# Reordering the side jobs of a pipelined two-layer graph attention kernel and reassigning them to the three shared PSUM banks

A Trainium2 kernel in raw Bass, reviewed for correctness before it was run.

## The reference

~~~python
import numpy as np
import jax
import jax.numpy as jnp
def _softmax(x, axis=-1):
    return jax.nn.softmax(x, axis=axis)
def _gelu(x):
    return jax.nn.gelu(x, approximate=True)
def _silu(x):
    return jax.nn.silu(x)
def _sigmoid(x):
    return jax.nn.sigmoid(x)
def _layernorm(x, axis=-1, eps=1e-05):
    m = jnp.mean(x, axis=axis, keepdims=True)
    v = jnp.var(x, axis=axis, keepdims=True)
    return (x - m) / jnp.sqrt(v + eps)
def _scatter_add(tgt, idx, src, axis=0):
    return tgt.at[idx].add(src)
def _segment_sum(src, seg, n):
    return jax.ops.segment_sum(src, seg, n)
kernel_name = 'mk_adj_preln_d2_adj_r2_a4334b'
def setup_inputs(seed: int=0):
    np.random.seed(seed)
    _w = jnp.asarray
    def _rec_inputs():
        import jax
        import jax.numpy as jnp
        _gk = jax.random.key(seed)
        x = -0.0005207 + 1.001 * jax.random.normal(jax.random.fold_in(_gk, 1), (32, 256, 256), jnp.float32)
        _a = jax.random.bernoulli(jax.random.fold_in(_gk, 2), 0.0078125, (32, 256, 256))
        _a = jnp.logical_or(_a, jnp.swapaxes(_a, -1, -2))
        _a = jnp.logical_or(_a, jnp.eye(256, dtype=bool))
        adj = _a
        return (x, adj)
    x, adj = _rec_inputs()
    def _L0_gnn_setup():
        import jax, jax.numpy as jnp
        import numpy as np
        EMB = 256
        HEADS = 8
        HEAD_DIM = 64
        INNER = HEADS * HEAD_DIM
        B, S = (2, 1024)
        SCALE = HEAD_DIM ** (-0.5)
        MIN_SCORE = -1000000000.0
        LN_EPS = 1e-05
        key = jax.random.key(seed)
        ks = jax.random.split(key, 6)
        x = jax.random.normal(ks[0], (B, S, EMB), dtype=jnp.float32)
        graph_mask = jax.random.uniform(ks[1], (B, S, S)) < 0.05
        gamma = jnp.ones((EMB,), jnp.float32)
        beta = jnp.zeros((EMB,), jnp.float32)
        w_qkv = jax.random.normal(ks[2], (3 * INNER, EMB), jnp.float32) * EMB ** (-0.5)
        w_out = jax.random.normal(ks[3], (EMB, INNER), jnp.float32) * INNER ** (-0.5)
        b_out = jnp.zeros((EMB,), jnp.float32)
        return {'x': x, 'graph_mask': graph_mask, 'gamma': gamma, 'beta': beta, 'w_qkv': w_qkv, 'w_out': w_out, 'b_out': b_out}
    _L0_gnn_all = _L0_gnn_setup()
    _L0_gnn_in = {k: v for k, v in _L0_gnn_all.items() if k in ('gamma', 'beta', 'w_qkv', 'w_out', 'b_out')}
    del _L0_gnn_all
    def _L1_gnn_setup():
        import jax, jax.numpy as jnp
        import numpy as np
        QUERY_DIM = 256
        HEADS = 4
        DIM_HEAD = 64
        INNER = HEADS * DIM_HEAD
        B, N = (4, 1024)
        key = jax.random.key(seed)
        ks = jax.random.split(key, 6)
        s = 1.0 / np.sqrt(QUERY_DIM)
        x = jax.random.normal(ks[0], (B, N, QUERY_DIM), dtype=jnp.float32)
        adjacency_mask = jax.random.randint(ks[1], (B, N, N), 0, 2) > 0
        Wq = jax.random.normal(ks[2], (QUERY_DIM, INNER), dtype=jnp.float32) * s
        Wk = jax.random.normal(ks[3], (QUERY_DIM, INNER), dtype=jnp.float32) * s
        Wv = jax.random.normal(ks[4], (QUERY_DIM, INNER), dtype=jnp.float32) * s
        Wo = jax.random.normal(ks[5], (INNER, QUERY_DIM), dtype=jnp.float32) * (1.0 / np.sqrt(INNER))
        bo = jnp.zeros((QUERY_DIM,), dtype=jnp.float32)
        return {'x': x, 'adjacency_mask': adjacency_mask, 'Wq': Wq, 'Wk': Wk, 'Wv': Wv, 'Wo': Wo, 'bo': bo}
    _L1_gnn_all = _L1_gnn_setup()
    _L1_gnn_in = {k: v for k, v in _L1_gnn_all.items() if k in ('Wq', 'Wk', 'Wv', 'Wo', 'bo')}
    del _L1_gnn_all
    return {'x': x, 'adj': adj, 'L0_gnn_gamma': _L0_gnn_in['gamma'], 'L0_gnn_beta': _L0_gnn_in['beta'], 'L0_gnn_w_qkv': _L0_gnn_in['w_qkv'], 'L0_gnn_w_out': _L0_gnn_in['w_out'], 'L0_gnn_b_out': _L0_gnn_in['b_out'], 'L1_gnn_Wq': _L1_gnn_in['Wq'], 'L1_gnn_Wk': _L1_gnn_in['Wk'], 'L1_gnn_Wv': _L1_gnn_in['Wv'], 'L1_gnn_Wo': _L1_gnn_in['Wo'], 'L1_gnn_bo': _L1_gnn_in['bo']}
def reference(x, adj, L0_gnn_gamma, L0_gnn_beta, L0_gnn_w_qkv, L0_gnn_w_out, L0_gnn_b_out, L1_gnn_Wq, L1_gnn_Wk, L1_gnn_Wv, L1_gnn_Wo, L1_gnn_bo):
    import jax
    import jax.numpy as jnp
    def _L0_gnn_ref(x, graph_mask, gamma, beta, w_qkv, w_out, b_out):
        import jax, jax.numpy as jnp
        import numpy as np
        EMB = 256
        HEADS = 8
        HEAD_DIM = 64
        INNER = HEADS * HEAD_DIM
        B, S = (2, 1024)
        SCALE = HEAD_DIM ** (-0.5)
        MIN_SCORE = -1000000000.0
        LN_EPS = 1e-05
        bsz, seq_len, _ = x.shape
        mu = jnp.mean(x, axis=-1, keepdims=True)
        var = jnp.mean(jnp.square(x - mu), axis=-1, keepdims=True)
        h = (x - mu) * jax.lax.rsqrt(var + LN_EPS) * gamma + beta
        qkv = h @ w_qkv.T
        q, k, v = jnp.split(qkv, 3, axis=-1)
        q = q.reshape(bsz, seq_len, HEADS, HEAD_DIM)
        k = k.reshape(bsz, seq_len, HEADS, HEAD_DIM)
        v = v.reshape(bsz, seq_len, HEADS, HEAD_DIM)
        scores = jnp.einsum('bihd,bjhd->bhij', q, k) * SCALE
        eye = jnp.eye(seq_len, dtype=bool)[None]
        mask = graph_mask | eye
        scores = jnp.where(mask[:, None], scores, MIN_SCORE)
        probs = jax.nn.softmax(scores, axis=-1)
        out = jnp.einsum('bhij,bjhd->bihd', probs, v)
        out = out.reshape(bsz, seq_len, INNER)
        return out @ w_out.T + b_out
    def _L1_gnn_ref(x, adjacency_mask, Wq, Wk, Wv, Wo, bo):
        import jax, jax.numpy as jnp
        import numpy as np
        QUERY_DIM = 256
        HEADS = 4
        DIM_HEAD = 64
        INNER = HEADS * DIM_HEAD
        B, N = (4, 1024)
        scale = DIM_HEAD ** (-0.5)
        def split_heads(t):
            b, n, _ = t.shape
            return t.reshape(b, n, HEADS, DIM_HEAD).transpose(0, 2, 1, 3)
        q = split_heads(x @ Wq)
        k = split_heads(x @ Wk)
        v = split_heads(x @ Wv)
        sim = jnp.einsum('bhid,bhjd->bhij', q, k) * scale
        neg = -jnp.finfo(sim.dtype).max
        sim = jnp.where(adjacency_mask[:, None, :, :], sim, neg)
        attn = jax.nn.softmax(sim, axis=-1)
        out = jnp.einsum('bhij,bhjd->bhid', attn, v)
        out = out.transpose(0, 2, 1, 3).reshape(x.shape[0], x.shape[1], INNER)
        return out @ Wo + bo
    h = jnp.maximum(_layernorm(x, axis=-1), 0.0)
    x = x + _L0_gnn_ref(h, adj, L0_gnn_gamma, L0_gnn_beta, L0_gnn_w_qkv, L0_gnn_w_out, L0_gnn_b_out)
    h = jnp.maximum(_layernorm(x, axis=-1), 0.0)
    x = x + _L1_gnn_ref(h, adj, L1_gnn_Wq, L1_gnn_Wk, L1_gnn_Wv, L1_gnn_Wo, L1_gnn_bo)
    return x
_drawn_inputs = setup_inputs
def setup_inputs(seed=0):
    import zlib
    import numpy as np
    out = dict(_drawn_inputs(seed))
    spreads = {'L0_gnn_gamma': (1.0, 0.2),
     'L0_gnn_beta': (0.0, 0.1),
     'L0_gnn_b_out': (0.0, 0.1),
     'L1_gnn_bo': (0.0, 0.1)}
    factors = {}
    for name, (base, spread) in spreads.items():
        noise = np.random.default_rng([zlib.crc32(name.encode()), seed]).standard_normal(out[name].shape)
        drawn = base * np.exp(spread * noise) if base else spread * noise
        out[name] = jnp.asarray(drawn.astype(out[name].dtype))
    for name, factor in factors.items():
        out[name] = (out[name] * factor).astype(out[name].dtype)
    return out
~~~

## The kernel before

This version passed the check below.

Parts that the change does not touch are left out, as marked.

~~~python
from contextlib import ExitStack
import concourse.bass as bass
from concourse import mybir
ALU = mybir.AluOpType
ACT = mybir.ActivationFunctionType
F32 = mybir.dt.float32
F32R = mybir.dt.float32r
BF16 = mybir.dt.bfloat16
U8 = mybir.dt.uint8
P = 128
HEAD = 64
PAIR = 2 * HEAD
EPS = 1e-5
MASKED = -3.0e38
LOWEST = -3.4e38
def graph_attention(nc, x, adj, w0, wo0, w1, wo1, gamma, beta, bias0, bias1, out):
    G, N, D = x.shape
    T = N // P
    K = D // P
    assert T == 2 and K == 2
    INNER0 = w0.shape[1] // 3
    INNER1 = w1.shape[1] // 3
    PAIRS0 = INNER0 // PAIR
    PAIRS1 = INNER1 // PAIR
    STEPS = PAIRS0 + PAIRS1
    SCALE = HEAD ** -0.5
    FIRST_TURN, LAST_TURN = -2, G + 1
    FULL_FIRST, FULL_LAST = 3, G - 4
    LOOPS = (FULL_LAST - FULL_FIRST + 1) // 2
    def exists(g):
        return 0 <= g < G
    def clamp(g):
        return min(max(g, 0), G)
    def step_exists(n, s):
        return exists(n) if s < PAIRS0 else exists(n - 1)
    def pairs_before(n, s):
        return (PAIRS0 * clamp(n) + PAIRS1 * clamp(n - 1) + (min(s, PAIRS0) if exists(n) else 0)
                + (max(s - PAIRS0, 0) if exists(n - 1) else 0))
    JOBS = {
        ("qk0", 0): (0, 1), ("qk0", 1): (1, 1), ("turn1", 0): (2, -1), ("out1", 0): (0, -2),
        ("qk1", 0): (1, -1), ("qk0", 2): (2, 1), ("v1", 0): (0, -1), ("qk0", 3): (1, 1),
        ("qk1", 1): (2, -1), ("turn0", 0): (0, 2), ("v0", 0): (1, 1), ("v0", 1): (0, 1), ("out0", 0): (2, 0),
    }
    EARLY = [[("qk0", 0)], [("turn1", 0), ("out1", 0)], [("qk0", 2)], [("qk0", 3)],
             [("turn0", 0), ("v0", 0)], [("out0", 0)]]
    LATE = [[("qk0", 1)], [("qk1", 0)], [("v1", 0)], [("qk1", 1)], [("v0", 1)], []]
    assert [j for s in range(STEPS) for j in EARLY[s] + LATE[s]] == list(JOBS)
    BANKS = 3
    SPLIT = ("qk0", "qk1", "turn0", "turn1")
    def job_exists(n, job):
        return exists(n + JOBS[job][1])
    def bank_jobs_before(n, job):
        bank, total = JOBS[job][0], 0
        for other, (b, shift) in JOBS.items():
            if b == bank:
                total += clamp(n + shift)
        for other in JOBS:
            if other == job:
                return total
            if JOBS[other][0] == bank and job_exists(n, other):
                total += 1
    def bank_jobs_through(n, job):
        return bank_jobs_before(n, job) + job_exists(n, job)
    def splits_before(n, job):
        total = sum(clamp(n + shift) for (name, _), (_, shift) in JOBS.items() if name in SPLIT)
        for other in JOBS:
            if other == job:
                return total
            if other[0] in SPLIT and job_exists(n, other):
                total += 1
    class Turn:
        def __init__(self, first, register=None):
            self.first, self.register = first, register
        def graph(self, shift):
            g = self.first + shift
            return g if self.register is None else self.register * 2 + g
        def rows(self, array, shift):
            g = self.first + shift
            return array[g] if self.register is None else array[g:][self.register * 2]
        def has(self, shift):
            return exists(self.first + shift)
    def after(turn, f):
        a = f(turn.first)
        if turn.register is None:
            return a
        assert a > 0
        per_pass = f(turn.first + 2) - a
        for m in range(turn.first, FULL_LAST - 1, 2):
            assert f(m + 2) - f(m) == per_pass
        return turn.register * per_pass + a
    def past(turn, f):
        if turn.register is None and f(turn.first) <= 0:
            return None
        return after(turn, f)
    def graphs(turn, shift):
        return after(turn, lambda n: clamp(n + shift + 1))
    def filled(turn, job):
        return after(turn, lambda n: bank_jobs_before(n, job) + 1)
    def drained(turn, job, later=0):
        return after(turn, lambda n: bank_jobs_through(n - later, job))
    def run(eng, one_turn):
        for n in range(FIRST_TURN, FULL_FIRST):
            one_turn(Turn(n))
        with eng.Fori(0, LOOPS) as i:
            one_turn(Turn(FULL_FIRST, i))
            one_turn(Turn(FULL_FIRST + 1, i))
        for n in range(FULL_LAST + 1, LAST_TURN + 1):
            one_turn(Turn(n))
    x_d = x.rearrange("g (t p) d -> g p t d", p=P)
    adj_d = adj.rearrange("g (t p) m -> g p t m", p=P)
    out_d = out.rearrange("g (t p) d -> g p t d", p=P)
    with ExitStack() as ctx:
        def sb(name, shape, dt=F32):
            return ctx.enter_context(nc.sbuf_tensor(name, shape, dt))
        def bank(name):
            return ctx.enter_context(nc.psum_tensor(name, [P, 512], F32))
        def sem(name):
            return ctx.enter_context(nc.semaphore(name))
        W0, WO0 = 0, K * 3 * INNER0
        W1 = WO0 + PAIRS0 * D
        WO1 = W1 + K * 3 * INNER1
        WEND = WO1 + PAIRS1 * D
        weights = sb("weights", [P, WEND])
        weights_hi = sb("weights_hi", [P, WEND], F32R)
        weights_lo = sb("weights_lo", [P, WEND], F32R)
        def weight_views(tile):
            return (tile[:, W0:WO0].rearrange("p (k c) -> p k c", k=K),
                    tile[:, WO0:W1].rearrange("p (k c) -> p k c", k=PAIRS0),
                    tile[:, W1:WO1].rearrange("p (k c) -> p k c", k=K),
                    tile[:, WO1:WEND].rearrange("p (k c) -> p k c", k=PAIRS1))
        w0_raw, wo0_raw, w1_raw, wo1_raw = weight_views(weights)
        w0_hi, wo0_hi, w1_hi, wo1_hi = weight_views(weights_hi)
        w0_lo, wo0_lo, w1_lo, wo1_lo = weight_views(weights_lo)
        identity = sb("identity", [P, P])
        off_diagonal = sb("off_diagonal", [P, T, N], BF16)
        gamma_col = sb("gamma_col", [P, K])
        beta_col = sb("beta_col", [P, K])
        bias0_rows = sb("bias0_rows", [P, T, D])
        bias1_rows = sb("bias1_rows", [P, T, D])
        minus_half = sb("minus_half", [P, T])
        carrier = sb("carrier", [P, STEPS + 3])
        x_in = sb("x_in", [P, T, D])
        relu_x = sb("relu_x", [P, T, D])
        h0 = sb("h0", [P, T, D])
        x_mid = sb("x_mid", [P, T, D])
        h1 = sb("h1", [P, T, D])
        stats = sb("stats", [P, 3, T, 6])
        moments = sb("moments", [P, 3, T, 2])
        eps_term = sb("eps_term", [P, 4, T])
        eps_tile = sb("eps_tile", [P, T])
        ln_scale = sb("ln_scale", [P, 2, T])
        x_again = sb("x_again", [P, T, D])
        residual0 = sb("residual0", [P, T, D])
        residual1 = sb("residual1", [P, T, D])
        y = sb("y", [P, T, D])
        adj0 = sb("adj0", [P, T, N], U8)
        adj1 = sb("adj1", [P, T, N], U8)
        mask_new = sb("mask_new", [P, T, N], BF16)
        mask0 = sb("mask0", [P, T, N], BF16)
        mask1 = sb("mask1", [P, T, N], BF16)
        h0T = sb("h0T", [P, K, N])
        h0T_hi = sb("h0T_hi", [P, 2, K, N], F32R)
        h0T_lo = sb("h0T_lo", [P, 2, K, N], F32R)
        h1T_hi = sb("h1T_hi", [P, K, N], F32R)
        h1T_lo = sb("h1T_lo", [P, K, N], F32R)
        qk0_hi = sb("qk0_hi", [P, 2, PAIRS0, 2 * N], F32R)
        qk0_lo = sb("qk0_lo", [P, 2, PAIRS0, 2 * N], F32R)
        qk1_hi = sb("qk1_hi", [P, PAIRS1, 2 * N], F32R)
        qk1_lo = sb("qk1_lo", [P, PAIRS1, 2 * N], F32R)
        values0 = sb("values0", [P, 2, T, INNER0])
        values1 = sb("values1", [P, T, INNER1])
        masked = sb("masked", [P, 2, 2, T, N])
        maxima = sb("maxima", [P, 2, 2, T])
        shift = sb("shift", [P, 2, 2, T])
        probs = sb("probs", [P, 2, 2, T, N])
        sums = sb("sums", [P, 2, 2, T])
        inverse = sb("inverse", [P, 2, 2, T])
        probsT = sb("probsT", [P, 2, 2, T, N])
        attn0_hi = sb("attn0_hi", [P, PAIRS0, N], F32R)
        attn0_lo = sb("attn0_lo", [P, PAIRS0, N], F32R)
        attn1_hi = sb("attn1_hi", [P, PAIRS1, N], F32R)
        attn1_lo = sb("attn1_lo", [P, PAIRS1, N], F32R)
        scores = [bank("scores_even"), bank("scores_odd")]
        turned = [bank("turned_even"), bank("turned_odd")]
        attended = bank("attended")
        jobs = [bank(f"jobs{b}") for b in range(BANKS)]
        w_loaded = [sem(f"w_loaded{c}") for c in range(4)]
        small_loaded = sem("small_loaded")
        x_loaded = sem("x_loaded")
        x_again_loaded = sem("x_again_loaded")
        adj0_loaded = sem("adj0_loaded")
        adj1_loaded = sem("adj1_loaded")
        y_stored = sem("y_stored")
        cleared = sem("cleared")
        constants = sem("constants")
        w_high = sem("w_high")
        w_low = sem("w_low")
        x_stats = sem("x_stats")
        x_moments = sem("x_moments")
        relu_written = sem("relu_written")
        relu_stats = sem("relu_stats")
        relu_moments = sem("relu_moments")
        eps0_written = sem("eps0_written")
        eps_squared_written = sem("eps_squared_written")
        var0_written = sem("var0_written")
        scale0_written = sem("scale0_written")
        h0_written = sem("h0_written")
        mid_stats = sem("mid_stats")
        mid_moments = sem("mid_moments")
        eps1_written = sem("eps1_written")
        scale1_written = sem("scale1_written")
        h1_written = sem("h1_written")
        residual0_written = sem("residual0_written")
        residual1_written = sem("residual1_written")
        mask_new_written = sem("mask_new_written")
        mask0_written = sem("mask0_written")
        mask1_written = sem("mask1_written")
        h0T_low = sem("h0T_low")
        high_written = sem("high_written")
        job_done = [sem(f"job_done{b}") for b in range(BANKS)]
        job_drained = [sem(f"job_drained{b}") for b in range(BANKS)]
        scores_done = sem("scores_done")
        scores_taken = sem("scores_taken")
        maxima_written = sem("maxima_written")
        shift_written = sem("shift_written")
        exps_written = sem("exps_written")
        inverse_written = sem("inverse_written")
        probs_written = sem("probs_written")
        turned_done = sem("turned_done")
        probsT_written = sem("probsT_written")
        attended_done = sem("attended_done")
        attn_high = sem("attn_high")
        attn_low = sem("attn_low")
        block = ctx.enter_context(nc.Block())
        def step_before(n, s):
            return (n, s - 1) if s else (n - 1, STEPS - 1)
        def has_step(turn, s):
            return step_exists(turn.first, s)
        def has_step_before(turn, s):
            return step_exists(*step_before(turn.first, s))
        @block.sync
        def _(sp):
            def load_weights():
                for c, (tile, source) in enumerate(((w0_raw, w0), (wo0_raw, wo0), (w1_raw, w1), (wo1_raw, wo1))):
                    sp.dma_start(tile, source.rearrange("(k p) c -> p k c", p=P)).then_inc(w_loaded[c], 16)
            def one_turn(turn):
# ... lines 247 to 258 left out
                if turn.has(-2):
                    sp.wait_ge(job_drained[JOBS["out1", 0][0]], drained(turn, ("out1", 0)))
                    sp.dma_start(turn.rows(out_d, -2), y[:, :, :]).then_inc(y_stored, 16)
            run(sp, one_turn)
            sp.wait_ge(y_stored, 16 * G)
        @block.gpsimd
        def _(pool):
# ... lines 266 to 302 left out
            def one_turn(turn):
                for s in range(STEPS):
                    if s == 0 and turn.has(-1):
                        scale1(turn)
                    if s == 2 and turn.has(-1):
                        old = past(turn, lambda n: bank_jobs_through(n, ("out1", 0)))
                        if old is not None:
                            pool.wait_ge(job_drained[JOBS["out1", 0][0]], old)
                        pool.wait_ge(job_drained[JOBS["out0", 0][0]], drained(turn, ("out0", 0), later=1))
                        pool.tensor_tensor(residual1[:, :, :], x_mid[:, :, :], bias1_rows[:, :, :],
                                           ALU.add).then_inc(residual1_written, 1)
                    if s == 3 and turn.has(0):
                        pool.wait_ge(x_again_loaded, 16 * graphs(turn, 0))
                        old = past(turn, lambda n: bank_jobs_through(n - 1, ("out0", 0)))
                        if old is not None:
                            pool.wait_ge(job_drained[JOBS["out0", 0][0]], old)
                        pool.tensor_tensor(residual0[:, :, :], x_again[:, :, :], bias0_rows[:, :, :],
                                           ALU.add).then_inc(residual0_written, 1)
# ... lines 321 to 327 left out
        def _(act):
# ... lines 329 to 357 left out
            def job(turn, j):
# ... lines 359 to 361 left out
                if not turn.has(g_shift):
                    return
                if name == "qk0":
                    act.wait_ge(job_done[b], filled(turn, j))
                    act.activation(qk0_hi[:, even, p, :], jobs[b][:, :], ACT.Copy).then_inc(high_written, 1)
                elif name == "qk1":
                    act.wait_ge(job_done[b], filled(turn, j))
                    act.activation(qk1_hi[:, p, :], jobs[b][:, :], ACT.Copy).then_inc(high_written, 1)
                elif name == "turn1":
                    act.wait_ge(job_done[b], filled(turn, j))
                    act.activation(h1T_hi[:, :, :], jobs[b][:, :].rearrange("p (k n) -> p k n", k=K),
                                   ACT.Relu).then_inc(high_written, 1)
                elif name == "turn0":
                    act.wait_ge(job_drained[b], drained(turn, j))
                    act.activation(h0T_hi[:, even, :, :], h0T[:, :, :], ACT.Copy).then_inc(high_written, 1)
                elif name == "v0":
                    act.wait_ge(job_done[b], filled(turn, j))
                    act.activation(values0[:, even, p, :], jobs[b][:, :], ACT.Copy)\
                       .then_inc(job_drained[b], 1)
                elif name == "v1":
                    act.wait_ge(job_done[b], filled(turn, j))
                    act.activation(values1[:, :, :], jobs[b][:, :].rearrange("p (t c) -> p t c", t=T),
                                   ACT.Copy).then_inc(job_drained[b], 1)
            def one_turn(turn):
# ... lines 386 to 395 left out
                for s in range(STEPS):
                    if has_step_before(turn, s):
                        copy_turned(turn, s)
                    if has_step(turn, s):
                        exps(turn, s, 0)
                    for j in EARLY[s]:
                        job(turn, j)
                    if has_step(turn, s):
                        exps(turn, s, 1)
                    if has_step_before(turn, s):
                        attended_high(turn, s)
                    for j in LATE[s]:
                        job(turn, j)
            run(act, one_turn)
        @block.vector
        def _(dve):
# ... lines 412 to 492 left out
            def norm1_moments(turn):
                dve.wait_ge(job_drained[JOBS["out0", 0][0]], drained(turn, ("out0", 0), later=1))
                find_moments(x_mid, 2, mid_stats, mid_moments, turn, -1)
            def norm1_apply(turn):
# ... lines 497 to 501 left out
            def job(turn, j):
# ... lines 503 to 505 left out
                if not turn.has(g_shift):
                    return
                if name == "qk0":
                    dve.wait_ge(high_written, after(turn, lambda n: splits_before(n, j) + 1))
                    dve.tensor_tensor(qk0_lo[:, even, p, :], jobs[b][:, :], qk0_hi[:, even, p, :].bitcast(F32),
                                      ALU.subtract).then_inc(job_drained[b], 1)
                elif name == "qk1":
                    dve.wait_ge(high_written, after(turn, lambda n: splits_before(n, j) + 1))
                    dve.tensor_tensor(qk1_lo[:, p, :], jobs[b][:, :], qk1_hi[:, p, :].bitcast(F32),
                                      ALU.subtract).then_inc(job_drained[b], 1)
                elif name == "turn1":
                    dve.wait_ge(high_written, after(turn, lambda n: splits_before(n, j) + 1))
                    dve.scalar_tensor_tensor(out=h1T_lo[:, :, :].rearrange("p k n -> p (k n)"), in0=jobs[b][:, :],
                                             scalar=0.0, in1=h1T_hi[:, :, :].rearrange("p k n -> p (k n)").bitcast(F32),
                                             op0=ALU.max, op1=ALU.subtract).then_inc(job_drained[b], 1)
                elif name == "turn0":
                    dve.wait_ge(job_done[b], filled(turn, j))
                    for k in range(K):
                        last = dve.tensor_scalar(h0T[:, k, :], jobs[b][:, k * N:(k + 1) * N], gamma_col[:, k:k + 1],
                                                 beta_col[:, k:k + 1], ALU.mult, ALU.add)
                    last.then_inc(job_drained[b], 1)
                elif name == "out0":
                    dve.wait_ge(job_done[b], filled(turn, j))
                    dve.wait_ge(residual0_written, graphs(turn, 0))
# ... lines 530 to 532 left out
                    dve.tensor_tensor(x_mid[:, :, :], jobs[b][:, :].rearrange("p (t d) -> p t d", t=T),
                                      residual0[:, :, :], ALU.add).then_inc(job_drained[b], 1)
                elif name == "out1":
                    dve.wait_ge(job_done[b], filled(turn, j))
                    dve.wait_ge(residual1_written, graphs(turn, -2))
# ... lines 538 to 542 left out
            def h0_low(turn):
                dve.wait_ge(high_written, after(turn, lambda n: splits_before(n, ("turn0", 0)) + 1))
                even = turn.first % 2
                dve.tensor_tensor(h0T_lo[:, even, :, :], h0T[:, :, :], h0T_hi[:, even, :, :].bitcast(F32),
# ... lines 547 to 558 left out
            def one_turn(turn):
                for s in range(STEPS):
# ... lines 561 to 576 left out
                    if has_step(turn, s):
                        invert(turn, s, 0)
                    for j in EARLY[s]:
                        job(turn, j)
                    if has_step(turn, s):
# ... lines 582 to 584 left out
                    if s == 3 and turn.has(2):
                        norm0_apply(turn)
                    for j in LATE[s]:
                        job(turn, j)
            run(dve, one_turn)
        @block.tensor
        def _(pe):
            def score(turn, s):
                if s < PAIRS0:
                    pe.wait_ge(job_drained[JOBS["qk0", s][0]], drained(turn, ("qk0", s), later=1))
                    hi, lo = qk0_hi[:, turn.first % 2, s, :], qk0_lo[:, turn.first % 2, s, :]
                else:
                    pe.wait_ge(job_drained[JOBS["qk1", s - PAIRS0][0]], drained(turn, ("qk1", s - PAIRS0)))
                    hi, lo = qk1_hi[:, s - PAIRS0, :], qk1_lo[:, s - PAIRS0, :]
                old = past(turn, lambda n: pairs_before(n, s))
# ... lines 600 to 620 left out
            def attend(turn, s):
                k, at = (s - 1) % 2, (s - 1) % STEPS
                n_first = turn.first - (s == 0)
                if at == 0:
                    pe.wait_ge(job_drained[JOBS["v0", 0][0]], drained(turn, ("v0", 0), later=1))
                    pe.wait_ge(job_drained[JOBS["v0", 1][0]], drained(turn, ("v0", 1), later=1))
                if at == PAIRS0:
                    pe.wait_ge(job_drained[JOBS["v1", 0][0]], drained(turn, ("v1", 0)))
                old = past(turn, lambda n: pairs_before(*step_before(n, s)))
                if old is not None:
# ... lines 631 to 652 left out
            def job(turn, j):
# ... lines 654 to 657 left out
                even = (turn.first + g_shift) % 2
                if name in ("qk0", "v0"):
                    if turn.first == -1:
                        pe.wait_ge(w_low, 1)
                    pe.wait_ge(h0T_low, graphs(turn, 1))
                elif name in ("qk1", "v1"):
                    pe.wait_ge(job_drained[JOBS["turn1", 0][0]], drained(turn, ("turn1", 0)))
                elif name == "turn0":
                    pe.wait_ge(h0_written, graphs(turn, 2))
                elif name == "turn1":
                    pe.wait_ge(h1_written, graphs(turn, -1))
                elif name == "out0":
                    if turn.first == 0:
                        pe.wait_ge(w_low, 4)
# ... lines 672 to 675 left out
                if old is not None:
                    pe.wait_ge(job_drained[b], old)
                if name == "qk0":
                    h = parts(h0T_hi, h0T_lo, lambda a, c: a[:, even, c, :])
                    for half in range(2):
                        at = half * INNER0 + p * PAIR
                        last = products(jobs[b][:, half * N:(half + 1) * N],
                                        parts(w0_hi, w0_lo, lambda a, c: a[:, c, at:at + PAIR]), h, K)
                elif name == "qk1":
                    h = parts(h1T_hi, h1T_lo, lambda a, c: a[:, c, :])
                    for half in range(2):
                        at = half * INNER1 + p * PAIR
                        last = products(jobs[b][:, half * N:(half + 1) * N],
                                        parts(w1_hi, w1_lo, lambda a, c: a[:, c, at:at + PAIR]), h, K)
                elif name == "v0":
                    last = products(jobs[b][:, 0:INNER0],
                                    parts(h0T_hi, h0T_lo, lambda a, c: a[:, even, c, p * P:(p + 1) * P]),
                                    parts(w0_hi, w0_lo, lambda a, c: a[:, c, 2 * INNER0:3 * INNER0]), K)
                elif name == "v1":
                    for t in range(T):
                        last = products(jobs[b][:, t * INNER1:(t + 1) * INNER1],
                                        parts(h1T_hi, h1T_lo, lambda a, c: a[:, c, t * P:(t + 1) * P]),
                                        parts(w1_hi, w1_lo, lambda a, c: a[:, c, 2 * INNER1:3 * INNER1]), K)
                elif name == "out0":
                    for t in range(T):
                        last = products(jobs[b][:, t * D:(t + 1) * D],
                                        parts(attn0_hi, attn0_lo, lambda a, c: a[:, c, t * P:(t + 1) * P]),
                                        parts(wo0_hi, wo0_lo, lambda a, c: a[:, c, :]), PAIRS0)
                elif name == "out1":
                    for t in range(T):
                        last = products(jobs[b][:, t * D:(t + 1) * D],
                                        parts(attn1_hi, attn1_lo, lambda a, c: a[:, c, t * P:(t + 1) * P]),
                                        parts(wo1_hi, wo1_lo, lambda a, c: a[:, c, :]), PAIRS1)
                else:
                    h = h0 if name == "turn0" else h1
                    for t in range(T):
                        for k in range(K):
# ... lines 713 to 715 left out
            def one_turn(turn):
                for s in range(STEPS):
                    if has_step(turn, s):
                        score(turn, s)
                    if has_step_before(turn, s):
                        turn_probs(turn, s)
                    for j in EARLY[s]:
                        job(turn, j)
                    if has_step_before(turn, s):
                        attend(turn, s)
                    for j in LATE[s]:
                        job(turn, j)
            pe.wait_ge(constants, 1)
            run(pe, one_turn)
def kernel(x, adj, L0_gnn_gamma, L0_gnn_beta, L0_gnn_w_qkv, L0_gnn_w_out, L0_gnn_b_out,
# ... lines 731 to 735 left out
    D = x.shape[-1]
    arrays = {
# ... lines 738 to 745 left out
        "bias0": np.ascontiguousarray(np.tile(np.asarray(L0_gnn_b_out), (x.shape[1] // P, 1))),
        "bias1": np.ascontiguousarray(np.tile(np.asarray(L1_gnn_bo), (x.shape[1] // P, 1))),
    }
    nc = bacc.Bacc("TRN2", target_bir_lowering=False, num_devices=1)
    args = [nc.dram_tensor(f"in_{name}", a.shape, mybir.dt.from_np(a.dtype), kind="ExternalInput").ap()
            for name, a in arrays.items()]
    args.append(nc.dram_tensor("out_x", x.shape, F32, kind="ExternalOutput").ap())
# ... lines 753 to 756 left out
~~~

## The change

The kernel runs two attention layers over 32 graphs as a software pipeline, fitting projections, transposes and output products between the attention steps on three shared PSUM banks. The change reorders those side jobs and redistributes the banks: the second-layer `qk1` pair 0 trades places with `qk0` pair 2, and the first-layer transpose `turn0` moves to the late slot of step 4, behind `v0` pair 0. Bank 1 then holds three `qk0` jobs and `turn0`, bank 2 the second-layer chain and `out0`, and bank 0 `qk0` pair 0, `out1` and the value projections. The bank and `high_written` wait values are still derived from the `JOBS` table, so each engine should follow the new order without other edits.

~~~diff
--- before.py
+++ after.py
@@ -37,14 +37,13 @@
         return (PAIRS0 * clamp(n) + PAIRS1 * clamp(n - 1) + (min(s, PAIRS0) if exists(n) else 0)
                 + (max(s - PAIRS0, 0) if exists(n - 1) else 0))
     JOBS = {
         ("qk0", 0): (0, 1), ("qk0", 1): (1, 1), ("turn1", 0): (2, -1), ("out1", 0): (0, -2),
-        ("qk1", 0): (1, -1), ("qk0", 2): (2, 1), ("v1", 0): (0, -1), ("qk0", 3): (1, 1),
-        ("qk1", 1): (2, -1), ("turn0", 0): (0, 2), ("v0", 0): (1, 1), ("v0", 1): (0, 1), ("out0", 0): (2, 0),
+        ("qk0", 2): (1, 1), ("qk1", 0): (2, -1), ("v1", 0): (0, -1), ("qk0", 3): (1, 1),
+        ("qk1", 1): (2, -1), ("v0", 0): (0, 1), ("turn0", 0): (1, 2), ("v0", 1): (0, 1), ("out0", 0): (2, 0),
     }
-    EARLY = [[("qk0", 0)], [("turn1", 0), ("out1", 0)], [("qk0", 2)], [("qk0", 3)],
-             [("turn0", 0), ("v0", 0)], [("out0", 0)]]
-    LATE = [[("qk0", 1)], [("qk1", 0)], [("v1", 0)], [("qk1", 1)], [("v0", 1)], []]
+    EARLY = [[("qk0", 0)], [("turn1", 0), ("out1", 0)], [("qk1", 0)], [("qk0", 3)], [("v0", 0)], [("out0", 0)]]
+    LATE = [[("qk0", 1)], [("qk0", 2)], [("v1", 0)], [("qk1", 1)], [("turn0", 0), ("v0", 1)], []]
     assert [j for s in range(STEPS) for j in EARLY[s] + LATE[s]] == list(JOBS)
     BANKS = 3
     SPLIT = ("qk0", "qk1", "turn0", "turn1")
     def job_exists(n, job):
~~~

## The check

The check is the build for the chip, then a run in the instruction-level simulator with its race detector on. The run must end, and the outputs must be finite and agree with the reference within bounds. The ways it can end:

A. it passes
B. a data race: two accesses to the same memory (SBUF, PSUM or DRAM) that nothing orders, a PSUM bank conflict among them
C. a semaphore race: a wait that different increments can meet, or an increment or clear that is not ordered with a wait and can change what the wait sees
D. deadlock or hang: instructions wait on each other for ever, whether the build finds the cycle, the simulator stops, or the run times out
E. NaN or inf turns up in an output or on the way
F. wrong values: finite, but they differ from the reference by more than the check allows
G. a read of memory that was never written or still holds another tile's data, or an access out of bounds
H. the build refuses the kernel: no space, an operand or instruction that the hardware rules do not allow, or a check of the builder such as low-precision accumulation
I. the chip stops the program with an error

## The review, before the run

**Order across engines.** PE, ACT and DVE all walk `EARLY[s]` and `LATE[s]`. The new lists concatenate to the new `JOBS` order: step 1 gives turn1, out1, qk0-2; step 2 gives qk1-0, v1; step 4 gives v0-0, turn0, v0-1. The assert therefore holds, and `bank_jobs_before` and `splits_before` count in execution order.

**Bank counts at n=3.**
- Bank 0 starts at 4+1+2+4+4=15. Its five fills end at 20, and n=4 starts at 5+2+3+5+5=20.
- Bank 1 starts at 3·4+5=17. Its fills are 18, 19, 20 and 21 for `turn0`; n=4 starts at 21.
- Bank 2 starts at 2+2+2+3=9. After four fills, n=4 starts at 13.
- Two turns therefore add 10, 8 and 8, constant over the loop, so the asserts in `after` hold.

**Edges.** At n=-2 only `turn0` runs: bank 1, nothing before it, fill 1. At n=-1 `qk0` pair 1 waits for one drain on bank 1, and bank 0 starts at zero. Jobs that do not exist are skipped by the same `exists` test everywhere.

**`high_written`.** ACT is its only producer. At n=3 it starts at 27, and the jobs reach 28 to 35 in the new order, with `qk0` pair 2 at 31, `qk1` pair 0 at 32 and `turn0` at 35. n=4 starts at 20+6+6+3=35.

**Mixed increments.** `job_drained[0]` is raised by DVE (`qk0`, `out1`) and ACT (`v1`, both `v0`). PE waits for the previous drain before each refill (`pe.wait_ge(job_drained[b], old)`), and the drainer is behind that fill, so the increments are totally ordered. Banks 1 and 2 are drained by DVE only. The same wait prevents a PSUM bank conflict. In the split jobs that read PSUM twice, ACT reads first and DVE reads after `high_written`.

**h0T and its halves.** ACT's `turn0` waits on `job_drained[b]`, now bank 1, and reads `h0T` after DVE wrote it. The next overwrite of `h0T` follows `h0_low`, which waited for that ACT copy. `h0T_hi[n%2]` was last read by `v0` pair 1 of turn n-1, and ACT already waited on its `job_done`. `h0T_lo` inherits that order through `high_written`. The `v0` jobs of turn n read the other parity.

**Other reused buffers.**
- `qk1_hi/lo` are overwritten after `job_done` of this turn's `qk1`, which PE issues after last turn's scores.
- `qk0` and `values0` have two parities; their old readers precede the producing job on PE.
- `h1T` still precedes both `qk1` jobs and `v1`, through the wait on `turn1`'s drain.
- `h0` is rewritten only after DVE waited for the previous `turn0`.

**Consumers.** `qk1` pair 0 drains at step 2 and pair 1 at step 3, before scores 4 and 5. `v1` drains before the attend at step 5. `attend` looks up both `v0` banks in `JOBS`, so two waits on bank 0 are correct. Residual, store and norm waits also go through `JOBS`.

**Weights.** The first `qk1` is in turn 1, after turn 0's `out0` waited for `w_low` 4. `v0` comes after `qk0`'s `w_low` wait.

**Least trusted place: where DVE calls `h0_low`.** Its call is not shown. `turn0` now drains in `LATE[4]`. If `h0_low` ran between `EARLY[4]` and `LATE[4]`, DVE would wait for ACT's copy, while ACT waits for DVE's later drain: a deadlock. The old order forces the call after `EARLY[4]`, so the candidates are the short omitted stretch after the second `has_step`, or the top of step 5. That stretch most plausibly holds the second `invert` and the low half of the attended output. The latter had to follow `EARLY[4]`, because ACT's `attended_high` comes after its early jobs. This leaves step 5 for `h0_low`, which is still behind `LATE[4]`. `norm0_apply` at step 3 still precedes `turn0`.

**Numerics, space and shapes.** Products, tiles and bank widths are unchanged. `v0` fills 512 columns and `turn0` fills 512 columns, one bank each.

Chances: A 84, B 3, C 2, D 8, E 0.5, F 1, G 0.5, H 0.5, I 0.5.

Forecast: A.

## The result

The version passed the check.

## An earlier try

An earlier version of this change deadlocked:

~~~text
DeadlockException: Deadlock detected!
simulate(): machine quiescent with 13 timeline(s) still parked — deadlock:
  core 0 I-1672: parked on SemWait { wait: SyncWait { sync_type: semaphore, id: 135, ant_name: Some("high_written"), wait_mode: sem_ge_imm, wait_value: Some(1), wait_reg: None }, receive_overhead_ns: 7 }
  core 0 I-1674: parked on DeviceAcquire { device: Engine { engine: DVE, component: WAIT_STAGE }, role: OTHER, parts: DeviceParts { mask: 65535, mode: 0 } }
  core 0 I-1675: parked on DeviceAcquire { device: Engine { engine: DVE, component: WAIT_STAGE }, role: OTHER, parts: DeviceParts { mask: 65535, mode: 0 } }
  core 0 I-1677: parked on DeviceAcquire { device: Engine { engine: DVE, component: WAIT_STAGE }, role: OTHER, parts: DeviceParts { mask: 65535, mode: 0 } }
  core 0 I-1679: parked on DeviceAcquire { device: Engine { engine: DVE, component: WAIT_STAGE }, role: OTHER, parts: DeviceParts { mask: 65535, mode: 0 } }
  core 0 I-1681: parked on DeviceAcquire { device: Engine { engine: DVE, component: WAIT_STAGE }, role: OTHER, parts: DeviceParts { mask: 65535, mode: 0 } }
[cut]
~~~

From that version to this one:

~~~diff
--- before.py
+++ after.py
@@ -33,22 +33,22 @@
         return min(max(g, 0), G)
     def step_exists(n, s):
         return exists(n) if s < PAIRS0 else exists(n - 1)
     def pairs_before(n, s):
         return (PAIRS0 * clamp(n) + PAIRS1 * clamp(n - 1) + (min(s, PAIRS0) if exists(n) else 0)
                 + (max(s - PAIRS0, 0) if exists(n - 1) else 0))
     JOBS = {
         ("qk0", 0): (0, 1), ("qk0", 1): (1, 1), ("turn1", 0): (2, -1), ("out1", 0): (0, -2),
         ("qk0", 2): (1, 1), ("qk1", 0): (2, -1), ("v1", 0): (0, -1), ("qk0", 3): (1, 1),
-        ("qk1", 1): (2, -1), ("v0", 0): (0, 1), ("v0", 1): (1, 1), ("turn0", 0): (0, 2), ("out0", 0): (2, 0),
+        ("qk1", 1): (2, -1), ("v0", 0): (0, 1), ("turn0", 0): (1, 2), ("v0", 1): (0, 1), ("out0", 0): (2, 0),
     }
-    EARLY = [[("qk0", 0)], [("turn1", 0), ("out1", 0)], [("qk1", 0)], [("qk0", 3)], [("v0", 0)], [("turn0", 0), ("out0", 0)]]
-    LATE = [[("qk0", 1)], [("qk0", 2)], [("v1", 0)], [("qk1", 1)], [("v0", 1)], []]
+    EARLY = [[("qk0", 0)], [("turn1", 0), ("out1", 0)], [("qk1", 0)], [("qk0", 3)], [("v0", 0)], [("out0", 0)]]
+    LATE = [[("qk0", 1)], [("qk0", 2)], [("v1", 0)], [("qk1", 1)], [("turn0", 0), ("v0", 1)], []]
     assert [j for s in range(STEPS) for j in EARLY[s] + LATE[s]] == list(JOBS)
     BANKS = 3
     SPLIT = ("qk0", "qk1", "turn0", "turn1")
     def job_exists(n, job):
         return exists(n + JOBS[job][1])
     def bank_jobs_before(n, job):
         bank, total = JOBS[job][0], 0
         for other, (b, shift) in JOBS.items():
             if b == bank:
~~~

## Why

The change holds because wait values and job order come from one table, and the hand-placed call `h0_low` outside it still falls behind the moved job.

**`h0_low` decides.** This DVE call waits for ACT's copy of `h0T`: `dve.wait_ge(high_written, after(turn, lambda n: splits_before(n, ("turn0", 0)) + 1))`. ACT's `turn0` copy in turn waits for DVE's drain: `act.wait_ge(job_drained[b], drained(turn, j))`. So DVE must run its `turn0` job before `h0_low`.

The earlier try had `turn0` in `EARLY[5]`, and a DVE instruction parked on `high_written` with `wait_value: Some(1)`. Among the waits shown, only turn n=-2 gives 1, since `turn0` is the only job that exists there and `splits_before` is 0. The smallest later value is 2, for `qk0` pair 0 at n=-1. The parked wait is therefore `h0_low` of the first turn. The message does not print that instruction's engine, but the next ones listed are parked on DVE's `WAIT_STAGE`.

In code order, DVE's stream had `h0_low` first and the `turn0` job of `EARLY[5]` behind it. ACT's stream had the `turn0` copy, which makes the first increment of `high_written`. DVE waited for that copy. The copy waited for the increment `last.then_inc(job_drained[b], 1)`, which stood behind the parked DVE wait.

The bank cannot explain that stop. At n=-2 `turn0` was the first fill of bank 0, with nothing before it.

In this version the job is in `LATE[4]` and the run ends. Together the two runs put the call between `LATE[4]` and `EARLY[5]`. At n=-2 `has_step` is false for every step, so `invert` does not run. That leaves the omitted lines 561 to 576, at step 5.

**Bank counts.** At n=3 the banks have seen 15, 17 and 9 jobs. A turn adds 5, 4 and 4, so two turns add 10, 8 and 8, which the assert in `after` accepts. Each refill waits in `pe.wait_ge(job_drained[b], old)`, and consumers look up banks through `JOBS`. A literal bank number left in a wait on a job that changed bank would count the wrong jobs (not run).

**Bank 0 has two drainers.** DVE drains `qk0` pair 0 and `out1`; ACT drains `v1` and `v0`. PE fills only after the previous drain, so the increments cannot change places.

**`high_written`.** ACT is its only producer in the code shown. At n=3 it goes from 27 to 35: `qk0` pair 2 takes 31, `qk1` pair 0 takes 32 and `turn0` takes 35. If ACT had kept the old order of those two jobs while DVE used the new one, DVE could subtract before the right high half exists (not run). Both engines walk the same lists, and the `assert` ties the lists to `JOBS`.

**`turn0` still precedes `v0` pair 1, and now follows pair 0.** `turn0` writes the half of `h0T_hi` for graph n+2, while `v0` pair 1 reads graph n+1, the other parity. The last reader of the written half is `v0` pair 1 of the previous turn, whose `job_done` ACT has already waited for.

**`qk1` pair 0 in step 2.** It still follows `turn1` in step 1, through `drained(turn, ("turn1", 0))`, and precedes the score at step 4.

**Not settled.** No time is shown, so any gain is open. `turn0` in `LATE[4]` on bank 0 was not run. The bodies of the left-out lines rest on the passing run alone.

## On a chip

The run rests on the simulator; nothing shown ran on a chip. The PSUM page of the Trainium skill says that two engines on one bank and quadrant at once raise a hardware error and can corrupt reads and drop writes; in the code shown semaphores, not timing, keep them apart. Whether the new order is faster on a chip is open.

## The review in hindsight

The forecast was right, and it named the right place: "Least trusted place: where DVE calls `h0_low`." It worked out the exact cycle, "DVE would wait for ACT's copy, while ACT waits for DVE's later drain: a deadlock", which is what the earlier try ran into with the job one slot later.

The deciding step was to use the old passing order as a bound ("The old order forces the call after `EARLY[4]`") and then to ask what the short omitted stretch could hold. Three lines after the second `has_step` suit the second `invert` and a guarded low half of the attended output, which would leave no room for `h0_low`. That part was likelihood, not proof, and the review said so with "most plausibly" and 8 for D. The earlier run supplies the other bound: the call comes before `EARLY[5]`.

The counts it gave (15, 17 and 9 jobs; 27 to 35 on `high_written`) check out against `JOBS`.

## What to carry to other kernels

When jobs move in a table that drives several in-order engines, counts derived from the table follow by themselves, but a hand-placed follow-up does not. List every instruction that waits on a moved job and is called outside the table, and place it in its own engine's order relative to the job's new slot. Check the first turn with real numbers: there a single job may exist, and a cycle can stop the kernel at a wait for 1.
